# A change to a kernel

A Trainium2 kernel in raw Bass. Each change is traced through the code before it is run; then its result is given, and at the end why.

## The inputs

From the reference program:

~~~python
kernel_name = 'mk_seq_postln_d4_jaxref_r8_ac17f0'
~~~

The reference program's inputs, by name, type and shape:

~~~text
L0_attn_x: float32 [8, 256, 128]
L0_attn_ig_w: float32 [8, 16, 16]
L0_attn_ig_b: float32 [8, 16]
L0_attn_ag_w: float32 [8, 16, 16]
L0_attn_ag_b: float32 [8, 16]
L0_attn_a_param: float32 [128]
L0_ffn_wqkv: float32 [2, 128, 1536]
L0_ffn_q_scale: float32 [2, 64]
L0_ffn_k_scale: float32 [2, 64]
L0_ffn_wo: float32 [2, 512, 128]
L0_ffn_ln_g: float32 [2, 128]
L0_ffn_ln_b: float32 [2, 128]
L0_ffn_w1: float32 [2, 128, 682]
L0_ffn_b1: float32 [2, 682]
L0_ffn_w2: float32 [2, 341, 128]
L0_ffn_b2: float32 [2, 128]
L1_attn_W_in: float32 [128, 512]
L1_attn_conv_w: float32 [256, 1, 4]
L1_attn_conv_b: float32 [256]
L1_attn_W_xproj: float32 [256, 33]
L1_attn_w_dt: float32 [256]
L1_attn_b_dt: float32 [256]
L1_attn_A_log: float32 [256, 16]
L1_attn_D_param: float32 [256]
L1_attn_W_out: float32 [256, 128]
L1_ffn_w_router: float32 [128, 32]
L1_ffn_w_gate: float32 [32, 128, 128]
L1_ffn_w_up: float32 [32, 128, 128]
L1_ffn_w_down: float32 [32, 128, 128]
L2_attn_la_wqs: float32 [16, 128, 64]
L2_attn_la_wks: float32 [16, 128, 64]
L2_attn_la_wvs: float32 [16, 128, 64]
L2_attn_la_pw: float32 [1024, 128]
L2_attn_la_pb: float32 [128]
L2_attn_la_g: float32 [128]
L2_attn_la_b: float32 [128]
L2_attn_lf_w1: float32 [128, 512]
L2_attn_lf_b1: float32 [512]
L2_attn_lf_w2: float32 [512, 128]
L2_attn_lf_b2: float32 [128]
L2_attn_lf_g: float32 [128]
L2_attn_lf_b: float32 [128]
L2_attn_sa_wqs: float32 [16, 128, 64]
L2_attn_sa_wks: float32 [16, 128, 64]
L2_attn_sa_wvs: float32 [16, 128, 64]
L2_attn_sa_pw: float32 [1024, 128]
L2_attn_sa_pb: float32 [128]
L2_attn_sa_g: float32 [128]
L2_attn_sa_b: float32 [128]
L2_attn_pf_w1: float32 [128, 512]
L2_attn_pf_b1: float32 [512]
L2_attn_pf_w2: float32 [512, 128]
L2_attn_pf_b2: float32 [128]
L2_attn_pf_g: float32 [128]
L2_attn_pf_b: float32 [128]
L2_ffn_router_w: float32 [8, 128]
L2_ffn_rg: float32 [8, 128, 512]
L2_ffn_ru: float32 [8, 128, 512]
L2_ffn_rd: float32 [8, 512, 128]
L2_ffn_sg: float32 [128, 1024]
L2_ffn_su: float32 [128, 1024]
L2_ffn_sd: float32 [1024, 128]
L3_attn_w_qkv: float32 [128, 384]
L3_attn_w_o: float32 [128, 128]
L3_attn_log_xi: float32 [16]
L3_ffn_weight: float32 [128, 128]
L3_ffn_alpha: float32 [1]
L3_ffn_bias: float32 [128]
~~~

## The kernel

This version passes the check below. Parts that the changes do not touch are left out, as marked.

~~~python
from collections import namedtuple
from contextlib import ExitStack
import numpy as np
import concourse.bass as bass
from concourse import mybir
F32 = mybir.dt.float32
I32 = mybir.dt.int32
BF16 = mybir.dt.bfloat16
ALU = mybir.AluOpType
ACT = mybir.ActivationFunctionType
AX = mybir.AxisListType
P = 128
B, L, D = 8, 256, 128
T = B * L
NT = T // P
TPB = L // P
# ... lines 17 to 54 left out
def tables():
# ... lines 56 to 84 left out
    out["trash"] = SLOTS + p[:, None] + P * np.arange(2 * NT)[None]
# ... lines 86 to 118 left out
def norm_pool(pool, s, n, i):
    norm_rstd(pool, s, n, i)
    if n.keep:
        pool.wait_ge(s.xn_ready.sem, s.xn_ready.at(i, 1))
        settle(pool, s)
        pool.tensor_copy(n.x_tok[:, bass.ds(i * L, L)], n.xn[:, :, :].rearrange("p t d -> p (t d)"))\
# ... lines 125 to 140 left out
def norm_buffers(ctx, nc, net, keep=False, in_psum=True):
    sb = lambda name, shape: ctx.enter_context(nc.sbuf_tensor(net.name(name), shape, F32))
    return group(st=sb("n_st", [P, TPB, 6]), mv=sb("n_mv", [P, TPB, 2]), ve=sb("n_ve", [P, TPB]),
                           rstd=sb("n_rstd", [P, TPB]), xn=sb("n_xn", [P, TPB, D]), neghalf=net.neghalf, eps=net.eps,
                           ident=net.tab("ident"), x_tok=net.x_tok, keep=keep, in_psum=in_psum)
# ... lines 146 to 153 left out
def stage_load(nc, net, io):
    s = open_stage(nc, net.pool, "xT_ps:4 xT_done:4 zero:1 in16:1 const:1 blocks0:1")
    with nc.Block() as block:
        @block.sync
        def _(sp):
            sp.dma_start(net.x_tok[:, :].rearrange("p (t d) -> p t d", d=D),
                         io["L0_attn_x"].rearrange("b (t p) d -> p (b t) d", p=P)).then_inc(net.ld_x, 16)
            sp.dma_start(net.tabs[:, :], io["tables"]).then_inc(net.ld_x, 16)
            wi, wa, bi, ba, ap_ = net.gates
            for dst, name in ((bi, "L0_attn_ig_b"), (ba, "L0_attn_ag_b")):
                sp.dma_start(dst[:, :], io[name].rearrange("h (w o) -> (h w) o", o=1)).then_inc(net.ld_a, 16)
            sp.dma_start(ap_[:, :], io["L0_attn_a_param"].rearrange("(w o) -> w o", o=1)).then_inc(net.ld_a, 16)
            sp.wait_ge(s.blocks0.sem, s.blocks0.at(0, 1))
            H, W = io["L0_attn_ig_w"].shape[0:2]
            for dst, name in ((wi, "L0_attn_ig_w"), (wa, "L0_attn_ag_w")):
                for h in range(H):
                    sp.dma_start(dst[h * W:(h + 1) * W, h * W:(h + 1) * W], io[name][h]).then_inc(net.ld_a, 16)
# ... lines 171 to 188 left out
        def _(pe):
            pe.wait_ge(net.ld_x, 32)
            for g in range(4):
                for t in range(4):
                    k = 4 * g + t
                    last = pe.transpose(net.bank[g][:, t * P:(t + 1) * P], net.x_tok[:, k * P:(k + 1) * P], net.tab("ident"))
                last.then_inc(s.xT_ps.sem, 1)
    close_stage(nc, net.pool)
def stage_recurrence(nc, net, io):
    with ExitStack() as ctx:
        sb = lambda name, shape: ctx.enter_context(nc.sbuf_tensor(net.name(name), shape, F32))
# ... lines 200 to 204 left out
        n = norm_buffers(ctx, nc, net)
# ... lines 206 to 210 left out
        with nc.Block() as block:
            @block.sync
            def _(sp):
                with nc.allow_non_contiguous_dma(reason="a few hundred biases, one to a partition"):
                    for dst, src in net.loads_sp:
                        sp.dma_start(dst, src).then_inc(net.ld_w, 16)
                for dst, src in net.loads_moe:
                    sp.dma_start(dst, src).then_inc(net.ld_moe, 16)
                for buf in net.slots:
                    for k in range(SLOTS // 512):
                        sp.dma_start(buf[k * 512:(k + 1) * 512, :].rearrange("(p r) d -> p (r d)", p=P), net.zero[:, :]).then_inc(net.zeroed, 16)
# ... lines 222 to 257 left out
            def _(act):
# ... lines 259 to 276 left out
                def copy_h(i, p):
                    settle(act, s)
                    act.activation(z[:, p, :], gx[:, bass.ds(i * L, L)], ACT.Copy).then_inc(s.z_ready.sem, 1)
# ... lines 280 to 282 left out
                with act.Fori(0, B // 2 - 1) as j:
                    for p in range(2):
# ... lines 285 to 287 left out
                        norm_act(act, s, i, net.bank[2][:, 0:L], net.xT[:, bass.ds(i * L, L)])
                for i in (B - 2, B - 1):
                    norm_act(act, s, i, net.bank[2][:, 0:L], net.xT[:, bass.ds(i * L, L)])
# ... lines 291 to 326 left out
def stage_local_attention(nc, net, io, l, src, dst):
    with ExitStack() as ctx:
        sb = lambda name, shape: ctx.enter_context(nc.sbuf_tensor(net.name(name), shape, F32))
        sb16 = lambda name, shape: ctx.enter_context(nc.sbuf_tensor(net.name(name), shape, BF16))
# ... lines 331 to 366 left out
        with nc.Block() as block:
            @block.sync
            def _(sp):
                for j, nm in enumerate(("L0_ffn_q_scale", "L0_ffn_k_scale")):
                    sp.dma_start(qsb[:, j, :], io[nm][l].partition_broadcast(P)).then_inc(net.ld_s, 16)
                net.ld_s_count += 32
                def middle(i, p):
                    sp.wait_ge(s.v_ready.sem, s.v_ready.at(i, TPB))
                    sp.dma_start(v[0:WIN, p, 2, :, :], v[WIN:P, p, 0, :, :]).then_inc(s.v_mid.sem, 16)
                    sp.dma_start(v[WIN:P, p, 2, :, :], v[0:WIN, p, 1, :, :]).then_inc(s.v_mid.sem, 16)
                with sp.Fori(0, B // 2) as j:
# ... lines 378 to 567 left out
            def _(act):
                act.wait_ge(s.clear.sem, s.clear.at(0, 1))
                def shift(i, p):
                    settle(act, s)
                    act.activation(hT[0:D // 2, p, :], src[0:D // 2, bass.ds(i * L, L)], ACT.Copy)
                    act.activation(hT[D // 2:D, p, 1:L], src[D // 2:D, bass.ds(i * L, L - 1)], ACT.Copy).then_inc(s.h_built.sem, 1)
# ... lines 574 to 639 left out
            def _(dve):
# ... lines 641 to 675 left out
                def add(i):
                    dve.wait_ge(s.y_ready.sem, s.y_ready.at(i, 1))
                    dve.tensor_tensor(dst[:, bass.ds(i * L, L)], O[0][:, 0:L], src[:, bass.ds(i * L, L)], ALU.add).then_inc(s.x_updated.sem, 1)
# ... lines 679 to 708 left out
def stage_gated_mlp(nc, net, io, l, x, final):
    with ExitStack() as ctx:
        sb = lambda name, shape: ctx.enter_context(nc.sbuf_tensor(net.name(name), shape, F32))
# ... lines 712 to 715 left out
        norms = lambda k: group(st=sb(k + "_st", [P, NT, 6]), mv=sb(k + "_mv", [P, NT, 2]), ve=sb(k + "_ve", [P, NT]), rstd=sb(k + "_rstd", [P, NT]))
# ... lines 717 to 894 left out
def stage_scan_inputs(nc, net, io, xc, sz):
    with ExitStack() as ctx:
        sb = lambda name, shape: ctx.enter_context(nc.sbuf_tensor(net.name(name), shape, F32))
# ... lines 898 to 900 left out
        with nc.Block() as block:
# ... lines 902 to 905 left out
            def _(pe):
                pe.wait_ge(net.ld_w, net.w_ready)
                with pe.Fori(0, B) as i:
                    for m in range(4):
                        read = s.xp_ready if m < 2 else s.sz_ready
                        pe.wait_ge(read.sem, read.at(i, 0))
                        pe.matmul(net.bank[m][:, 0:L], net.w_in[:, m * P:(m + 1) * P], net.xT[:, bass.ds(i * L, L)],
                                  start=True, stop=True).then_inc(s.xz.sem, 1)
            @block.scalar
            def _(act):
                with act.Fori(0, B) as i:
                    for c in range(2):
                        act.wait_ge(s.xz.sem, s.xz.at(i, c + 3))
                        act.activation(sz[:, c, bass.ds(i * L, L)], net.bank[2 + c][:, 0:L], ACT.Silu).then_inc(s.sz_ready.sem, 1)
                    for c in range(2):
                        act.wait_ge(s.taps.sem, s.taps.at(i, 2 * (NCONV - 1) + c + 1))
                        act.activation(xc[:, c, bass.ds(i * L, L)], acc[:, c, :], ACT.Silu).then_inc(s.xc_ready.sem, 1)
# ... lines 923 to 944 left out
def stage_scan(nc, net, io, xc, sz):
    with ExitStack() as ctx:
        sb = lambda name, shape, dt=F32: ctx.enter_context(nc.sbuf_tensor(net.name(name), shape, dt))
# ... lines 948 to 951 left out
        n = norm_buffers(ctx, nc, net, keep=True)
# ... lines 953 to 979 left out
        with nc.Block() as block:
            @block.gpsimd
            def _(pool):
# ... lines 983 to 1002 left out
                def batch(i, behind):
                    for k in range(NS):
# ... lines 1005 to 1008 left out
                        pool.tensor_tensor(dB[:, k % R, :, :], dx[:, :, bass.ds(i * L, L)], both(b_rows[:, k % R, :]), ALU.mult)\
# ... lines 1010 to 1017 left out
            def _(pe):
# ... lines 1019 to 1057 left out
                def batch(i, behind):
                    for k in range(NS):
                        if behind or k >= R:
                            pe.wait_ge(s.readout.sem, s.readout.at(i, k - R + 1))
                        tok = bass.ds(i * L, L)
# ... lines 1063 to 1078 left out
            def _(act):
# ... lines 1080 to 1115 left out
                def keep(i):
                    norm_act(act, s, i, y_bank[:, L:2 * L], net.xT[:, bass.ds(i * L, L)])
                    act.activation(n.x_tok[:, bass.ds(i * L, L)], n.xn[:, :, :].rearrange("p t d -> p (t d)"), ACT.Copy).then_inc(s.kept.sem, 1)
                def batch(i, behind):
                    for k in range(NS):
# ... lines 1121 to 1127 left out
                        for c in range(2):
                            act.activation(dA[k % 2][:, c, 1:L], delta[:, c, bass.ds(i * L + 1, L - 1)], ACT.Exp, scale=a_neg[:, c, k:k + 1])\
                                .then_inc(s.decay.sem, 1)
                        if k == 12:
                            act.wait_ge(s.y_ready.sem, s.y_ready.at(i, 0))
                            settle(act, s)
                            act.activation(xs[:, :], net.xT[:, bass.ds(i * L, L)], ACT.Copy).then_inc(s.xs_ready.sem, 1)
# ... lines 1135 to 1141 left out
            def _(dve):
# ... lines 1143 to 1194 left out
                def skip(i):
                    dve.wait_ge(s.summed.sem, s.summed.at(i, NS))
                    for c in range(2):
                        dve.scalar_tensor_tensor(y1[:, c, :], xc[:, c, bass.ds(i * L, L)], net.d_par[:, c:c + 1], sum_bank[:, c * L:(c + 1) * L],
                                                 ALU.mult, ALU.add).then_inc(s.y1_ready.sem, 1)
                def gate(i):
                    dve.wait_ge(s.y1_ready.sem, s.y1_ready.at(i, 2))
                    dve.wait_ge(s.y_ready.sem, s.y_ready.at(i, 0))
                    dve.tensor_tensor(y2[:, :, :], y1[:, :, :], sz[:, :, bass.ds(i * L, L)], ALU.mult).then_inc(s.y2_ready.sem, 1)
                def batch(i, behind):
                    for k in range(NS):
                        if behind or k >= 1:
                            scan(i, k - 1)
                        if behind or k >= 2:
                            read(i, k - 2, behind)
                        if behind and k == 3:
                            skip(i - 1)
                        if behind and k == 4:
                            gate(i - 1)
                        if behind and k == 9:
                            norm_stats(dve, s, n, i - 1, y)
                        if behind and k == 12:
                            norm_apply(dve, s, n, i - 1, y)
                batch(0, False)
                with dve.Fori(1, B) as i:
                    batch(i, True)
                scan(B - 1, NS - 1)
                read(B - 1, NS - 2)
                read(B - 1, NS - 1)
                skip(B - 1)
# ... lines 1225 to 1230 stand in the diff
    link(dve.tensor_tensor(eq, probs, wide(best), ALU.is_ge))
    link(dve.tensor_tensor(eq, eq, iota, ALU.mult))
    link(dve.tensor_reduce(index, eq, AX.X, ALU.min))
    link(dve.tensor_tensor(hot, iota, wide(index), ALU.is_equal))
def running_count(dve, link, net, pre, within, totals, n):
    link(dve.memset(pre[:, 0, :], 0.0))
    for t in range(1, NT):
        link(dve.tensor_tensor(pre[:, t, :], pre[:, t - 1, :], totals[:, t - 1, :], ALU.add))
    link(dve.tensor_tensor(pre[:, :, :], pre[:, :, :], within, ALU.add))
def slots_of(dve, link, b, pre, hot, index, trash, capacity, scatter, gather, accepted):
    link(dve.tensor_tensor(b.tmp, pre, hot, ALU.mult))
    link(dve.tensor_reduce(b.pos, b.tmp, AX.X, ALU.add))
    link(dve.tensor_scalar(accepted, b.pos, float(capacity), None, ALU.is_le))
    link(dve.scalar_tensor_tensor(b.slot, index, float(capacity), b.pos, ALU.mult, ALU.add))
    link(dve.tensor_scalar(b.slot, b.slot, float(64 * capacity - 1), None, ALU.add))
    link(dve.tensor_tensor(b.kept, b.slot, accepted, ALU.mult))
    link(dve.tensor_copy(gather, b.kept))
    link(dve.tensor_tensor(b.slot, b.slot, trash, ALU.subtract))
    link(dve.tensor_tensor(b.slot, b.slot, accepted, ALU.mult))
    link(dve.tensor_tensor(b.slot, b.slot, trash, ALU.add))
    link(dve.tensor_copy(scatter, b.slot))
def stage_switch_experts(nc, net, io):
    with ExitStack() as ctx:
        sb = lambda name, shape, dt=F32: ctx.enter_context(nc.sbuf_tensor(net.name(name), shape, dt))
        prob, eq, hot, pre = (sb(k, [P, NT, E1]) for k in ("prob", "equal", "hot", "pre"))
        top, tot, inv, gate, index, acc, pos, slot, kept = (sb(k, [P, NT]) for k in (
            "top", "total", "inv", "gate", "index", "accepted", "pos", "slot", "kept"))
        scatter, gather = sb("scatter", [P, NT], I32), sb("gather", [P, NT], I32)
        KT = SLOTS // P
        rows, rowsT = sb("rows", [P, KT, D]), sb("rowsT", [P, SLOTS])
        act_g, hid = sb("act_g", [P, 2, 4 * C1]), sb("hid", [P, 2, 4 * C1])
        y, yg = sb("y", [P, E1, D]), sb("y_token", [P, NT, D])
        st, mv, root, rstd = sb("n_st", [P, NT, 6]), sb("n_mv", [P, NT, 2]), sb("n_root", [P, NT]), sb("n_rstd", [P, NT])
        xn = sb("n_xn", [P, 2, TPB, D])
        STEPS = E1 // 4
        GROUPS, COPIES, RING = 15, 14, 5
        s = open_stage(nc, net.pool, f"v:80 logits:1 fold_ps:{2 * GROUPS} fold_sb:{2 * COPIES} w_res:2 shifted:1 exp:1 hot:1 counts:1 slots:1 rowsT_ps:5 rowsT:5 g_ps:{STEPS} u_ps:{STEPS} "
                       f"silu:{STEPS} hid:{STEPS} y_ps:{STEPS} y_sb:{STEPS} doubled:4 combined:{NT} stats:{NT} agg:{B} root:{B} rstd:{B} "
                       f"xn_ready:{B} xnT_ready:{B} x_updated:{B}")
        arrived = [ctx.enter_context(nc.semaphore(net.name("rows_in"))) for _ in range(B)]
        bank = net.bank
        b3 = lambda k: bank[k][:, :].rearrange("p (t e) -> p t e", e=E1)
        wide = lambda ap: ap.unsqueeze(2).to_broadcast([P, NT, E1])
        iota = net.tab("iota32").unsqueeze(1).to_broadcast([P, NT, E1])
        moved, stored = net.moved, net.stored
        plain = lambda ap: ap.rearrange("d h k -> d (h k)")
        given = [ap for ap, *_ in net.loads2[0:10]]
        heads = [(plain(q), plain(k), plain(v), p) for q, k, v, p, _ in (given[0:5], given[5:10])]
        by_head = lambda ap: ap.rearrange("p (h d) -> p h d", d=D)
        scores_w = [(by_head(q), by_head(k)) for q, k, v, p in heads]
        values_w = [(by_head(v), p) for q, k, v, p in heads]
        w_res = [net.zero[:, m * D:(m + 1) * D] for m in range(2)]
        y_flat = y[:, :, :].rearrange("p e d -> p (e d)")
        kept_at = lambda m, j: (3 * m + j) % 4 * AH * ADK
        turned = lambda m, j, c: y_flat[:, kept_at(m, j) + c * P:kept_at(m, j) + (c + 1) * P]
        fold_bank = lambda m, n: bank[3 + (GROUPS * m + n) % RING]
        def fold_free(eng, m, n):
            m, n = (m, n - RING) if n >= RING else (m - 1, n - RING + GROUPS)
            if m < 0:
                return
            if n == 10:
                eng.wait_ge(s.w_res.sem, s.w_res.at(0, m + 1))
            else:
                eng.wait_ge(s.fold_sb.sem, s.fold_sb.at(0, COPIES * m + (n + 1 if n < 10 else n)))
        with nc.Block() as block:
            def fold(pe, m):
                row = lambda h: slice(ADK * (h % 2), ADK * (h % 2) + ADK)
                for n in range(6):
                    j, b = n // 2, n % 2
                    fold_free(pe, m, n)
# ... lines 1301 to 1344 left out
            def _(pe):
                pe.wait_ge(net.ld_w, net.w_ready)
                for t in range(NT):
# ... lines 1348 to 1356 left out
                pe.wait_ge(net.rows_in, 16)
# ... lines 1358 to 1391 left out
            def _(act):
# ... lines 1393 to 1407 left out
                for g in range(4):
                    of = net.x_tok[:, g * 512:(g + 1) * 512]
# ... lines 1410 to 1420 left out
            def _(dve):
# ... lines 1422 to 1428 left out
                dve.tensor_tensor(prob[:, :, :], b3(0), wide(top[:, :]), ALU.subtract).then_inc(s.shifted.sem, 1)
                dve.wait_ge(s.exp.sem, s.exp.at(0, 1))
                link(dve.tensor_reduce(tot[:, :], prob[:, :, :], AX.X, ALU.add))
                link(dve.reciprocal(inv[:, :], tot[:, :]))
                link(dve.tensor_tensor(prob[:, :, :], prob[:, :, :], wide(inv[:, :]), ALU.mult))
                choose_first(dve, link, prob[:, :, :], iota, gate[:, :], eq[:, :, :], index[:, :], hot[:, :, :], E1)
                dve.nop().then_inc(s.hot.sem, 1)
                dve.wait_ge(s.counts.sem, s.counts.at(0, 1))
                running_count(dve, link, net, pre, b3(1), b3(2), E1)
                b = group(tmp=eq[:, :, :], pos=pos[:, :], slot=slot[:, :], kept=kept[:, :])
                slots_of(dve, link, b, pre[:, :, :], hot[:, :, :], index[:, :], net.tab("trash")[:, 0:NT], C1,
                         scatter[:, :], gather[:, :], acc[:, :])
                link(dve.tensor_tensor(gate[:, :], gate[:, :], acc[:, :], ALU.mult))
                dve.nop().then_inc(s.slots.sem, 1)
                dve.wait_ge(net.zeroed, net.zero_ready)
                for m in range(2):
                    dve.wait_ge(s.fold_ps.sem, s.fold_ps.at(0, GROUPS * m + 11))
                    dve.tensor_tensor(w_res[m], net.tab("ident"), fold_bank(m, 10)[:, 0:D], ALU.subtract).then_inc(s.w_res.sem, 1)
                for j in range(STEPS):
                    dve.wait_ge(s.silu.sem, s.silu.at(0, j + 1))
                    dve.wait_ge(s.u_ps.sem, s.u_ps.at(0, j + 1))
                    if j >= 2:
                        dve.wait_ge(s.y_ps.sem, s.y_ps.at(0, j - 1))
                    dve.tensor_tensor(hid[:, j % 2, :], act_g[:, j % 2, :], bank[2 + j % 2][:, 0:4 * C1], ALU.mult).then_inc(s.hid.sem, 1)
                def combine(i):
                    dve.wait_ge(arrived[i], 16 * TPB)
                    dve.wait_ge(s.doubled.sem, s.doubled.at(0, i // 2 + 1))
                    for t in range(TPB * i, TPB * (i + 1)):
                        dve.scalar_tensor_tensor(yg[:, t, :], yg[:, t, :], gate[:, t:t + 1], net.x_tok[:, t * P:(t + 1) * P], ALU.mult, ALU.add)\
                            .then_inc(s.combined.sem, 1)
                def statistics(i):
                    for t in range(TPB * i, TPB * (i + 1)):
                        dve.wait_ge(s.combined.sem, s.combined.at(0, t + 1))
                        dve.bn_stats(st[:, t, :], yg[:, t, :]).then_inc(s.stats.sem, 1)
                    for t in range(TPB * i, TPB * (i + 1)):
                        dve.wait_ge(s.stats.sem, s.stats.at(0, t + 1))
                        last = dve.bn_aggr(mv[:, t, :], st[:, t, :])
                    last.then_inc(s.agg.sem, 1)
                def normalise(i):
                    of = slice(TPB * i, TPB * (i + 1))
                    dve.wait_ge(s.root.sem, s.root.at(0, i + 1))
                    dve.reciprocal(rstd[:, of], root[:, of]).then_inc(s.rstd.sem, 1)
                    dve.wait_ge(s.rstd.sem, s.rstd.at(0, i + 1))
                    if i >= 2:
                        dve.wait_ge(s.xnT_ready.sem, s.xnT_ready.at(0, i - 1))
                    for t in range(TPB * i, TPB * (i + 1)):
                        last = dve.tensor_scalar(xn[:, i % 2, t % TPB, :], yg[:, t, :], mv[:, t, 0:1], rstd[:, t:t + 1], ALU.subtract, ALU.mult)
                    last.then_inc(s.xn_ready.sem, 1)
                for i in range(B):
                    combine(i)
                    if i >= 1:
                        normalise(i - 1)
                    statistics(i)
                normalise(B - 1)
            @block.gpsimd
            def _(pool):
# ... lines 1485 to 1494 stand in the diff
            def _(sp):
                with nc.allow_non_contiguous_dma(reason="biases, one to a partition"):
                    for to, of, done in net.loads2:
                        sp.dma_start(to, of).then_inc(done, 16)
                sp.wait_ge(moved, 16 * NT)
                sp.dma_start(rows[:, :, :], net.slots[0][0:SLOTS, :].rearrange("(k p) d -> p k d", p=P)).then_inc(net.rows_in, 16)
                sp.wait_ge(s.y_sb.sem, s.y_sb.at(0, STEPS))
                sp.dma_start(net.slots_out[0].rearrange("(e c) d -> c e d", c=C1), y[0:C1, :, :]).then_inc(stored, 16)
    close_stage(nc, net.pool)
def stage_mha(nc, net, w, mask, src, dst, load=()):
    with ExitStack() as ctx:
        sb = lambda name, shape: ctx.enter_context(nc.sbuf_tensor(net.name(name), shape, F32))
        K = 4
        TURNS = T // (K * P)
        BL = P // NL
        HW = AH * NL
        RING = 6 * K
        halves = lambda ap: ap.rearrange("p (h d) -> p h d", d=D)
        scores_w, values_w = (halves(w.q[:, :]), halves(w.k[:, :])), (halves(w.v[:, :]), w.p)
        qk_w = lambda h: scores_w[h // 8][:, h % 8, :]
        vp_w = lambda h: values_w[h // 8][:, h % 8, :]
        w_res = net.zero[:, 0:D] if mask is None else net.zero[:, D:2 * D]
        U, Z = sb("U", [P, 2, AH, P]), sb("Z", [P, AH, P])
        xs, x_tok = sb("xs", [P, K, P]), sb("x_rows", [P, 2, D])
        S, A = sb("prob", [P, AH, NL]), sb("probT", [P, 2, HW])
        top, tot, inv = sb("top", [P, AH]), sb("total", [P, AH]), sb("inv", [P, AH])
        st, mv, ve, rstd, xn = sb("st", [P, 6]), sb("mv", [P, 2, 2]), sb("ve", [P, 2]), sb("rstd", [P, 2]), sb("xn", [P, 2, D])
        s = open_stage(nc, net.pool, f"settled:0 xs_ready:{K} ring_ps:{RING} ring:{RING} "
                       f"scored:{K} masked:{K} top:{K} shifted:{K} exped:{K} total:{K} inv:{K} prob:{K} probT:{K} "
# ... lines 1524 to 1538 left out
        with nc.Block() as block:
            @block.sync
            def _(sp):
                with nc.allow_non_contiguous_dma(reason="biases, one to a partition, and a small router"):
                    for to, of, done in load:
                        sp.dma_start(to, of).then_inc(done, 16)
# ... lines 1545 to 1553 left out
            def _(pe):
# ... lines 1555 to 1577 left out
                def turn(i, first, last):
                    if first:
                        ring(i, -1, first, last)
                    for k in range(K):
# ... lines 1582 to 1593 left out
                        for b in range(BL):
                            blk = slice(NL * b, NL * (b + 1))
                            pe.matmul(bank[4 + b][:, :], x_tok[blk, k % 2, :], A[blk, k % 2, :], start=True, stop=True).then_inc(s.z_ps.sem, 1)
# ... lines 1597 to 1602 left out
            def _(act):
                def load_x(i, k):
                    settle(act, s)
                    act.activation(xs[:, k % K, :], src[:, bass.ds(i * K * P + k * P, P)], ACT.Copy).then_inc(s.xs_ready.sem, 1)
                def ring(i, here):
                    for n, what, m, g in here:
                        act.wait_ge(s.ring_ps.sem, s.ring_ps.at(i, n + 1))
                        if what == "n":
                            settle(act, s)
                            act.activation(dst[:, bass.ds(i * K * P + m * P, P)], bank[n % 2][:, 0:P], ACT.Identity,
                                           scale=w.g[:, :], bias=w.b[:, :]).then_inc(s.ring.sem, 1)
                        elif g == 0:
                            act.activation(x_tok[:, m % 2, :], bank[n % 2][:, 0:P], ACT.Copy).then_inc(s.ring.sem, 1)
# ... lines 1616 to 1681 left out
def stage_relu_mlp(nc, net, w, x, final, order, order_to):
    with ExitStack() as ctx:
        sb = lambda name, shape: ctx.enter_context(nc.sbuf_tensor(net.name(name), shape, F32))
# ... lines 1685 to 1687 left out
        norms = lambda k: group(st=sb(k + "_st", [P, NT, 6]), mv=sb(k + "_mv", [P, NT, 2]), ve=sb(k + "_ve", [P, NT]), rstd=sb(k + "_rstd", [P, NT]))
# ... lines 1689 to 1702 left out
        with nc.Block() as block:
# ... lines 1704 to 1718 left out
            def _(pe):
# ... lines 1720 to 1753 left out
                def turn_end(b):
# ... lines 1755 to 1757 left out
                    for t in range(TPB):
                        last = pe.transpose(zT[:, tok(t)], net.x_tok[:, b * L + t * P:b * L + (t + 1) * P], ident)
# ... lines 1760 to 1806 left out
            def _(dve):
# ... lines 1808 to 1827 left out
                def turn(t, real):
# ... lines 1829 to 1833 left out
                    if final and real(t - 3):
                        apply(t - 3, end, s_end, z_bank, lambda k: net.x_tok[:, tok(k)])
# ... lines 1836 to 1843 left out
    close_stage(nc, net.pool)
def stage_top2_experts(nc, net, io):
    with ExitStack() as ctx:
        sb = lambda name, shape, dt=F32: ctx.enter_context(nc.sbuf_tensor(net.name(name), shape, dt))
        st, mv, root, rstd = sb("n_st", [P, NT, 6]), sb("n_mv", [P, NT, 2]), sb("n_root", [P, NT]), sb("n_rstd", [P, NT])
        prob, rest, eq, hot1, hot2, pre = (sb(k, [P, NT, E2]) for k in ("prob", "rest", "equal", "hot1", "hot2", "pre"))
        (top, tot, inv, p1, p2, i1, i2, acc1, acc2, pos, slot, kept, ms, rms) = (sb(k, [P, NT]) for k in (
            "top", "total", "inv", "p1", "p2", "index1", "index2", "acc1", "acc2", "pos", "slot", "kept", "mean_sq", "rms"))
        scatter, gather = sb("scatter", [P, 2, NT], I32), sb("gather", [P, 2, NT], I32)
        sq = sb("square", [P, D])
        KT = SLOTS // P
        rows, rowsT = sb("rows", [P, KT, D]), sb("rowsT", [P, SLOTS])
        FC = IR // P
        act_g, hid = sb("act_g", [P, 2, C2]), sb("hid", [P, 2, FC, C2])
        yg1, yg2 = sb("y_first", [P, NT, D]), sb("y_second", [P, NT, D])
        y = sb("y", [P, 2, 3, D])
        SC = IS // P
        sgate, shid = sb("shared_gate", [P, 2, L]), sb("shared_hid", [P, 2, SC, L])
        shared = sb("shared", [P, NT, D])
        HALF, EARLY = B // 2, B - 1
        MS = [(0, P), (P, P), (2 * P, C2 - 2 * P)]
        s = open_stage(nc, net.pool, f"v:120 logits:1 squares:{NT} mean:1 rms:1 shifted:1 exp:1 hot:1 counts:1 slots:2 rowsT_ps:5 rowsT:5 "
                       f"g_ps:{E2 * FC} u_ps:{E2 * FC} silu:{E2 * FC} hid:{E2 * FC} y_ps:{E2} y_sb:{E2} "
                       f"sg_ps:{SC} su_ps:{SC} s_silu:{SC} s_hid:{SC} shared_ps:1 shared:1 first:{NT} both:{NT} stats:{NT} agg:{B} root:2 rstd:2 "
                       f"xn_ready:{B} xnT_ready:{B} x_updated:{B}")
        arrived = [ctx.enter_context(nc.semaphore(net.name("rows_in"))) for _ in range(B)]
        bank = net.bank
        b3 = lambda k: bank[k][:, 0:NT * E2].rearrange("p (t e) -> p t e", e=E2)
        wide = lambda ap: ap.unsqueeze(2).to_broadcast([P, NT, E2])
        iota = net.tab("iota32")[:, 0:E2].unsqueeze(1).to_broadcast([P, NT, E2])
        rg, ru = (net.moe_w[k][:, :, :].rearrange("p e f -> p (e f)").rearrange("p (e i) -> p e i", e=E2) for k in range(2))
        rd = net.moe_w[2][:, :, :].rearrange("p (e c) d -> p e c d", e=E2)
        moved, stored = net.moved2, net.stored2
        with nc.Block() as block:
            gate_bank, up_bank = (lambda c: bank[3 + c % 2]), (lambda c: bank[5 + c % 2])
            def down(pe, e):
                pe.wait_ge(s.hid.sem, s.hid.at(0, FC * (e + 1)))
                if e >= 1:
                    pe.wait_ge(s.y_sb.sem, s.y_sb.at(0, e))
                for m, (at, w) in enumerate(MS):
                    for c in range(FC):
                        last = pe.matmul(bank[4][0:w, m * P:(m + 1) * P], hid[:, e % 2, c, at:at + w], rd[:, e, c, :], start=(c == 0), stop=(c == FC - 1))
                last.then_inc(s.y_ps.sem, 1)
            @block.tensor
            def _(pe):
                pe.wait_ge(net.ld_w3, net.w3_ready)
                for t in range(NT):
                    last = pe.matmul(bank[0][:, t * E2:(t + 1) * E2], net.xT[:, t * P:(t + 1) * P], net.router2[:, :], start=True, stop=True)
                last.then_inc(s.logits.sem, 1)
                pe.wait_ge(s.hot.sem, s.hot.at(0, 1))
                flat = eq[:, :, :].rearrange("p t e -> p (t e)")
                pe.matmul(bank[1][:, 0:NT * E2], net.tab("tri"), flat, start=True, stop=True)
                pe.matmul(bank[2][:, 0:NT * E2], net.tab("ones"), flat, start=True, stop=True).then_inc(s.counts.sem, 1)
                def shared_down(i):
                    pe.wait_ge(s.s_hid.sem, s.s_hid.at(i, SC))
                    pe.wait_ge(s.shared.sem, s.shared.at(i, 0))
                    for t in range(TPB):
                        tok = slice(t * P, (t + 1) * P)
# ... lines 1902 to 1915 left out
                pe.wait_ge(net.rows_in, 32)
# ... lines 1917 to 1942 left out
            def copy_y(act, e):
                act.wait_ge(s.y_ps.sem, s.y_ps.at(0, e + 1))
                if e >= 2:
                    act.wait_ge(stored[e % 2], 16 * 2 * (e // 2))
# ... lines 1947 to 1949 left out
            def _(act):
                for t in range(NT):
                    act.activation(sq[:, :], net.x_tok[:, t * P:(t + 1) * P], ACT.Square, accum_out=ms[:, t:t + 1]).then_inc(s.squares.sem, 1)
# ... lines 1953 to 1997 left out
            def _(dve):
# ... lines 1999 to 2003 left out
                dve.wait_ge(s.squares.sem, s.squares.at(0, NT))
# ... lines 2005 to 2024 left out
                for k, (hot, index, acc, p) in enumerate(((hot1, i1, acc1, p1), (hot2, i2, acc2, p2))):
                    slots_of(dve, link, b, pre[:, :, :], hot[:, :, :], index[:, :], net.tab("trash")[:, k * NT:(k + 1) * NT], C2,
                             scatter[:, k, :], gather[:, k, :], acc[:, :])
                    link(dve.tensor_tensor(p[:, :], p[:, :], inv[:, :], ALU.mult))
                    link(dve.tensor_tensor(p[:, :], p[:, :], acc[:, :], ALU.mult))
                    dve.nop().then_inc(s.slots.sem, 1)
                def shared_batch(i):
                    for c in range(SC):
                        dve.wait_ge(s.s_silu.sem, s.s_silu.at(i, c + 1))
                        dve.wait_ge(s.su_ps.sem, s.su_ps.at(i, c + 1))
                        if i >= 2:
                            dve.wait_ge(s.shared_ps.sem, s.shared_ps.at(i - 1, 0))
                        dve.tensor_tensor(shid[:, i % 2, c, :], sgate[:, c % 2, :], up_bank(c)[:, 0:L], ALU.mult).then_inc(s.s_hid.sem, 1)
                for i in range(HALF):
                    shared_batch(i)
                for e in range(E2):
                    for c in range(FC):
                        j = FC * e + c
                        dve.wait_ge(s.silu.sem, s.silu.at(0, j + 1))
                        dve.wait_ge(s.u_ps.sem, s.u_ps.at(0, j + 1))
                        if e >= 2:
                            dve.wait_ge(s.y_ps.sem, s.y_ps.at(0, e - 1))
                        dve.tensor_tensor(hid[:, e % 2, c, :], act_g[:, j % 2, :], bank[2 + j % 2][:, 0:C2], ALU.mult).then_inc(s.hid.sem, 1)
                def combine(i):
                    dve.wait_ge(arrived[i], 32 * TPB)
                    dve.wait_ge(s.shared.sem, s.shared.at(i, 1))
                    for t in range(TPB * i, TPB * (i + 1)):
                        dve.scalar_tensor_tensor(yg1[:, t, :], yg1[:, t, :], p1[:, t:t + 1], shared[:, t, :], ALU.mult, ALU.add).then_inc(s.first.sem, 1)
                    for t in range(TPB * i, TPB * (i + 1)):
                        dve.wait_ge(s.first.sem, s.first.at(0, t + 1))
                        dve.scalar_tensor_tensor(yg1[:, t, :], yg2[:, t, :], p2[:, t:t + 1], yg1[:, t, :], ALU.mult, ALU.add).then_inc(s.both.sem, 1)
                    for t in range(TPB * i, TPB * (i + 1)):
                        dve.wait_ge(s.both.sem, s.both.at(0, t + 1))
                        dve.bn_stats(st[:, t, :], yg1[:, t, :]).then_inc(s.stats.sem, 1)
                    for t in range(TPB * i, TPB * (i + 1)):
                        dve.wait_ge(s.stats.sem, s.stats.at(0, t + 1))
                        last = dve.bn_aggr(mv[:, t, :], st[:, t, :])
                    last.then_inc(s.agg.sem, 1)
                def inverse(k, first, end):
                    of = slice(TPB * first, TPB * end)
                    dve.wait_ge(s.root.sem, s.root.at(0, k + 1))
                    dve.reciprocal(rstd[:, of], root[:, of]).then_inc(s.rstd.sem, 1)
                    dve.wait_ge(s.rstd.sem, s.rstd.at(0, k + 1))
                def normalise(i):
                    for t in range(TPB * i, TPB * (i + 1)):
                        last = dve.tensor_scalar(yg2[:, t, :], yg1[:, t, :], mv[:, t, 0:1], rstd[:, t:t + 1], ALU.subtract, ALU.mult)
                    last.then_inc(s.xn_ready.sem, 1)
                shared_batch(HALF)
                combine(0)
                shared_batch(HALF + 1)
                combine(1)
                combine(2)
                shared_batch(HALF + 2)
                combine(3)
                combine(4)
                shared_batch(HALF + 3)
                combine(5)
                combine(6)
                inverse(0, 0, EARLY)
                for i in range(4):
                    normalise(i)
                combine(B - 1)
                for i in range(4, EARLY):
                    normalise(i)
                inverse(1, EARLY, B)
                normalise(B - 1)
            @block.gpsimd
            def _(pool):
                pool.wait_ge(s.mean.sem, s.mean.at(0, 1))
                pool.tensor_tensor(rms[:, :], ms[:, :], net.neghalf[:, 0:NT], ALU.pow).then_inc(s.rms.sem, 1)
                pool.wait_ge(net.zeroed, net.zero_ready)
# ... lines 2096 to 2101 stand in the diff
                    pool.wait_ge(half, 16 * 2 * E2 // 2)
# ... lines 2103 to 2108 stand in the diff
            def _(sp):
                sp.wait_ge(moved, 16 * 2 * NT)
                sp.dma_start(rows[:, :, :], net.slots[1][0:SLOTS, :].rearrange("(k p) d -> p k d", p=P)).then_inc(net.rows_in, 16)
                for e in range(E2):
                    sp.wait_ge(s.y_sb.sem, s.y_sb.at(0, e + 1))
                    at = e * C2
                    sp.dma_start(net.slots_out[1][at:at + 2 * P, :].rearrange("(k p) d -> p k d", p=P), y[:, e % 2, 0:2, :]).then_inc(stored[e % 2], 16)
                    sp.dma_start(net.slots_out[1][at + 2 * P:at + C2, :], y[0:C2 - 2 * P, e % 2, 2, :]).then_inc(stored[e % 2], 16)
    close_stage(nc, net.pool)
def stage_decayed_attention(nc, net, io):
    with ExitStack() as ctx:
        sb = lambda name, shape: ctx.enter_context(nc.sbuf_tensor(net.name(name), shape, F32))
        sb16 = lambda name, shape: ctx.enter_context(nc.sbuf_tensor(net.name(name), shape, BF16))
        n = norm_buffers(ctx, nc, net)
        W, CH, HR = 32, RH // HPG, RDH // 2
        SPAN = L + P
        xi, rate = sb("xi", [P, RH]), sb("rate", [P, RH // 2])
        qk = sb("qk_wide", [P, TPB, 2, RH, W])
        prod = sb("prod", [P, 4, 8, 2, HR])
        q16, k16 = (sb16(k, [P, CH, L]) for k in ("q16", "k16"))
        v = sb("v", [P, 2, TPB, RH, W])
        free = net.moe_w[2][:, :, :].rearrange("p e f -> p (e f)").rearrange("p (k c t) -> p k c t", k=4, c=CH)
        qT, kT = [free[:, k] for k in (0, 1)], [free[:, k] for k in (2, 3)]
        top, top16 = sb("top", [P, TPB, HPG, CH]), sb16("top16", [P, TPB, HPG, CH])
        top_parts, top_row = sb("top_parts", [P, TPB, HPG, W]), sb16("minus_top", [P, SPAN])
        pick = sb16("pick", [P, CH])
        prob = sb("prob", [P, CH, HPG, SPAN])
# ... lines 2136 to 2154 left out
        with nc.Block() as block:
            @block.sync
            def _(sp):
                sp.dma_start(xi[:, :], io["L3_attn_log_xi"].partition_broadcast(P)).then_inc(net.ld_xi, 16)
                w, alpha, bias = ternary_inputs(net)
                sp.dma_start(w, io["L3_ffn_weight"]).then_inc(net.ld_t, 16)
                sp.dma_start(alpha, io["L3_ffn_alpha"].partition_broadcast(P)).then_inc(net.ld_t, 16)
                sp.dma_start(bias, io["L3_ffn_bias"].rearrange("(o d) -> o d", o=1)).then_inc(net.ld_t, 16)
# ... lines 2163 to 2355 left out
            def _(act):
# ... lines 2357 to 2388 left out
                def run(i, p, ahead, behind):
# ... lines 2390 to 2401 left out
                    if behind:
                        norm_act(act, s, i - 1, xnT_bank, net.xT[:, bass.ds((i - 1) * L, L)])
# ... lines 2404 to 2507 left out
def stage_ternary(nc, net, io, out):
    with ExitStack() as ctx:
        sb = lambda name, shape: ctx.enter_context(nc.sbuf_tensor(net.name(name), shape, F32))
# ... lines 2511 to 2513 left out
        st, mv, ve, rstd = sb("n_st", [P, NT, 6]), sb("n_mv", [P, NT, 2]), sb("n_ve", [P, NT]), sb("n_rstd", [P, NT])
# ... lines 2515 to 2520 left out
        with nc.Block() as block:
            @block.sync
            def _(sp):
                each = B // PARTS
                for k in range(PARTS):
                    sp.wait_ge(s.xn_ready.sem, s.xn_ready.at(0, each * (k + 1)))
                    sp.dma_start(out[each * k:each * (k + 1)].rearrange("b (t p) d -> p (b t) d", p=P),
                                 net.x_tok[:, each * k * L:each * (k + 1) * L].rearrange("p (t d) -> p t d", d=D)).then_inc(net.out_done, 16)
                sp.wait_ge(net.out_done, 16 * PARTS)
# ... lines 2530 to 2557 left out
            def _(dve):
# ... lines 2559 to 2581 left out
                def apply(b):
                    dve.wait_ge(s.rstd.sem, s.rstd.at(0, b + 1))
                    for t in tiles(b):
                        last = dve.tensor_scalar(net.x_tok[:, tok(t)], y_bank(b)[:, tok(t % TPB)], mv[:, t, 0:1], rstd[:, t:t + 1], ALU.subtract, ALU.mult)
# ... lines 2586 to 2592 left out
def network(nc, io, out):
    at, width = table_layout()
    with ExitStack() as ctx:
        sb = lambda name, shape: ctx.enter_context(nc.sbuf_tensor(name, shape, F32))
        net = Shared()
        net.count = 0
        def name(base):
            net.count += 1
            return f"{base}_{net.count}"
        net.name = name
        net.tabs = sb("tabs", [P, width])
        net.tab = lambda n: net.tabs[:, at[n][0]:at[n][0] + at[n][1]]
        net.xT, net.x_tok = sb("xT", [P, T]), sb("x_tok", [P, T])
        net.neghalf, net.eps = sb("neghalf", [P, 64]), sb("eps", [P, 64])
        net.ident16, net.lmask16, net.cmask16 = (ctx.enter_context(nc.sbuf_tensor(k, [P, w], BF16)) for k, w in (
            ("ident16", P), ("lmask16", L + P), ("cmask16", L + P)))
        net.pick16 = ctx.enter_context(nc.sbuf_tensor("pick16", [P, PART], BF16))
        net.bank = [ctx.enter_context(nc.psum_tensor(f"bank{k}", [P, 512], F32)) for k in range(8)]
        sem = lambda name: ctx.enter_context(nc.semaphore(name))
        net.ld_x, net.ld_w, net.ld_moe, net.ld_a, net.out_done = (sem(n) for n in ("ld_x", "ld_w", "ld_moe", "ld_a", "out_done"))
        net.pool = [sem(f"stage_signal_{k}") for k in range(60)]
        net.loads_sp, net.loads_moe = [], []
        net.ld_s, net.ld_s_count = sem("ld_s"), 0
        net.xw = sb("x_work", [P, T])
# ... lines 2617 to 2626 left out
        net.small = lambda key, l: small[key, l][:, :]
        net.w_in, net.w_out, net.w_xproj = sb("w_in", [P, 2 * DIN]), sb("w_out", [P, 2, D]), sb("w_xproj", [P, 2, XP])
        net.conv_w, net.conv_b, net.w_dt = sb("conv_w", [P, 2, NCONV]), sb("conv_b", [P, 2]), sb("w_dt", [1, DIN])
        net.b_dt, net.a_log, net.d_par = sb("b_dt", [P, 2]), sb("a_log", [P, 2, NS]), sb("d_par", [P, 2])
# ... lines 2631 to 2637 left out
        net.w_router = sb("w_router", [P, E1])
        net.loads_sp.append((net.w_router[:, :], io["L1_ffn_w_router"]))
        net.moe_w = [sb(f"moe_w{k}", [P, E1, P]) for k in range(3)]
        net.loads_moe = [(net.moe_w[k][:, :, :], io[nm].rearrange("e h f -> h e f"))
                         for k, nm in enumerate(("L1_ffn_w_gate", "L1_ffn_w_up", "L1_ffn_w_down"))]
        net.moved, net.stored, net.fetched, net.rows_in, net.zeroed = (sem(k) for k in ("moved", "stored", "fetched", "rows_in", "zeroed"))
        net.slots = [nc.dram_tensor(f"slots{k}", [SLOTS + (k + 1) * T, D], F32, kind="Internal").ap() for k in range(2)]
        net.slots_out = [nc.dram_tensor(f"slots_out{k}", [SLOTS, D], F32, kind="Internal").ap() for k in range(2)]
        net.zero = sb("zero", [P, 512])
        net.loads2, net.loads3 = [], []
        net.ld_w2, net.ld_w3, net.moved2, net.fetched2, net.ld_xi, net.ld_t = (
            sem(k) for k in ("ld_w2", "ld_w3", "moved2", "fetched2", "ld_xi", "ld_t"))
        net.stored2 = [sem(f"stored2_{k}") for k in range(2)]
        net.zero_ready = 16 * 2 * (SLOTS // 512)
        first_layer = ExitStack()
        fb = lambda name, shape: first_layer.enter_context(nc.sbuf_tensor(name, shape, F32))
        net.wqkv = [fb(f"wqkv{l}", [P, 3 * INNER]) for l in range(DEPTH)]
        net.wo = [fb(f"wo{l}", [P, INNER // P, D]) for l in range(DEPTH)]
# ... lines 2656 to 2658 left out
        net.gates = [fb(k, [P, P]) for k in ("ig_blocks", "ag_blocks")] + [fb(k, [P, 1]) for k in ("ig_b", "ag_b", "a_par")]
        net.w1 = [fb(f"w1_{l}", [P, 2 * HID]) for l in range(DEPTH)]
        net.w2 = [fb(f"w2_{l}", [P, len(HCH), D]) for l in range(DEPTH)]
# ... lines 2662 to 2665 left out
        net.w_ready = 16 * len(net.loads_sp)
# ... lines 2667 to 2673 left out
        with ExitStack() as scope:
            xc, sz = (scope.enter_context(nc.sbuf_tensor(k, [P, 2, T], F32)) for k in ("xc", "silu_z"))
            stage_scan_inputs(nc, net, io, xc, sz)
            stage_scan(nc, net, io, xc, sz)
        net.router2, net.sg, net.su, net.sd = sb("router2", [P, E2]), sb("sg", [P, IS]), sb("su", [P, IS]), sb("sd", [P, IS // P, D])
        net.w_qkv3, net.w_o3 = sb("w_qkv3", [P, 3 * D]), sb("w_o3", [P, D])
# ... lines 2680 to 2694 left out
def second_weights(nc, net, io, scope):
    sb = lambda name, shape: scope.enter_context(nc.sbuf_tensor(name, shape, F32))
# ... lines 2697 to 2703 left out
        for to, nm in ((m.q, "_wqs"), (m.k, "_wks"), (m.v, "_wvs")):
# ... lines 2705 to 2713 left out
    net.loads2 = [(a, b, net.ld_w2) for a, b in net.loads2]
    net.w2_ready = 16 * len(net.loads2)
    f = "L2_ffn_"
    flat = lambda k: net.moe_w[k][:, :, :].rearrange("p e f -> p (e f)").rearrange("p (e i) -> p e i", e=E2)
    net.loads3 = [(flat(0), io[f + "rg"].rearrange("e h i -> h e i")), (flat(1), io[f + "ru"].rearrange("e h i -> h e i")),
                  (net.moe_w[2][:, :, :], io[f + "rd"].rearrange("e (c p) d -> p (e c) d", p=P)),
                  (net.router2[:, :], io[f + "router_w"].rearrange("e h -> h e")),
                  (net.sg[:, :], io[f + "sg"]), (net.su[:, :], io[f + "su"]),
                  (net.sd[:, :, :], io[f + "sd"].rearrange("(c p) d -> p c d", p=P)),
                  (net.w_qkv3[:, :], io["L3_attn_w_qkv"]), (net.w_o3[:, :], io["L3_attn_w_o"])]
    net.loads3 = [(a, b, net.ld_w3) for a, b in net.loads3]
    net.w3_ready = 16 * len(net.loads3)
# ... lines 2726 to 2738 left out
def kernel(**inputs):
# ... lines 2740 to 2746 left out
    given["tables"] = _np.concatenate(list(tables().values()), axis=1)
# ... lines 2748 to 2755 left out
~~~

## The check

Each version is built for the chip and then run in the instruction-level simulator with its race detector on. The run must end, and the outputs must be finite and agree with the reference within bounds. A version can fail by a data race, a semaphore race, a deadlock, NaN or inf, wrong values, a read of memory that it has not written, or a refusal by the build. The simulator fills memory that was never written with NaN and refuses most reads of bytes that still belong to an earlier tile.

## Change 1, to the kernel above

~~~diff
--- before.py
+++ after.py
@@ -1225,6 +1225,7 @@
                 gate(B - 1)
                 norm_dve(dve, s, n, B - 1, y)
     close_stage(nc, net.pool)
+OPEN = 2
 def choose_first(dve, link, probs, iota, best, eq, index, hot, n):
     wide = lambda ap: ap.unsqueeze(2).to_broadcast([P, NT, n])
     link(dve.tensor_reduce(best, probs, AX.X, ALU.max))
@@ -1485,10 +1486,14 @@
                 pool.wait_ge(s.slots.sem, s.slots.at(0, 1))
                 pool.wait_ge(net.zeroed, net.zero_ready)
                 for t in range(NT):
+                    if t >= OPEN:
+                        pool.wait_ge(moved, 16 * (t - OPEN + 1))
                     pool.indirect_dma_start(net.slots[0], bass.IndirectOffsetOnAxis(ap=scatter[:, t:t + 1], axis=0),
                                             net.x_tok[:, t * P:(t + 1) * P], None).then_inc(moved, 16)
                 pool.wait_ge(stored, 16)
                 for t in range(NT):
+                    if t >= OPEN:
+                        pool.wait_ge(arrived[(t - OPEN) // TPB], 16 * ((t - OPEN) % TPB + 1))
                     pool.indirect_dma_start(yg[:, t, :], None, net.slots_out[0],
                                             bass.IndirectOffsetOnAxis(ap=gather[:, t:t + 1], axis=0)).then_inc(arrived[t // TPB], 16)
             @block.sync
@@ -2096,6 +2101,9 @@
                 for k in range(2):
                     pool.wait_ge(s.slots.sem, s.slots.at(0, k + 1))
                     for t in range(NT):
+                        n = NT * k + t
+                        if n >= OPEN:
+                            pool.wait_ge(moved, 16 * (n - OPEN + 1))
                         pool.indirect_dma_start(net.slots[1], bass.IndirectOffsetOnAxis(ap=scatter[:, k, t:t + 1], axis=0),
                                                 net.x_tok[:, t * P:(t + 1) * P], None).then_inc(moved, 16)
                 for half in stored:
@@ -2103,6 +2111,9 @@
                 for i in range(B):
                     for k, to in enumerate((yg1, yg2)):
                         for t in range(TPB * i, TPB * (i + 1)):
+                            n = 2 * TPB * i + TPB * k + t % TPB - OPEN
+                            if n >= 0:
+                                pool.wait_ge(arrived[n // (2 * TPB)], 16 * (n % (2 * TPB) + 1))
                             pool.indirect_dma_start(to[:, t, :], None, net.slots_out[1],
                                                     bass.IndirectOffsetOnAxis(ap=gather[:, k, t:t + 1], axis=0)).then_inc(arrived[i], 16)
             @block.sync
~~~

### Trace

1. The hunks, in order.
- Hunk 1 adds the module constant `OPEN = 2` between two functions.
- Hunk 2 adds waits on `moved` before scatters t >= 2 into `net.slots[0]`, and waits on `arrived[...]` before gathers t >= 2 into `yg`.
- Hunk 3 adds waits on `moved` (`net.moved2`) before scatters n >= 2 into `net.slots[1]`.
- Hunk 4 adds waits on `arrived[n // (2 * TPB)]` before gathers into `yg1` and `yg2`.
No buffer, bank or shape changes.

2. Names. `OPEN` is read inside stage functions that run after module load, so it is defined. Does `OPEN` or `n` shadow something? In `stage_top2_experts` the gpsimd block's printed lines use `k`, `t`, `i`, `half`; no `n` is used as a norm group there. `n` is local to `_(pool)`, assigned before use in both loops.

3. Constants: B=8, L=256, P=128, so T=2048, NT=16, TPB=2.

4. Hunk 2, scatter. Trip t=0 and t=1: no wait. t=2: `pool.wait_ge(moved, 16 * 1)`, with two DMAs issued, maximum 32. t=8: wait 112 with eight issued, maximum 128. t=15: wait 224 with 15 issued, maximum 240. Each target is below what has been issued, so no hang.

5. Is the intermediate value a semaphore race? The Trainium skill's DMA page states that a DMA's 16 increments come from engines finishing independently, and that with two DMAs in flight on one semaphore, a wait for 16·(k+1) can pass before DMA k has landed, since DMA k+1's early increments fill the count. At t=2, DMAs 0 and 1 are both in flight on `moved`; value 16 can be reached by 9 increments of one and 7 of the other. So the wait `moved >= 16` can be met by different increments. With a window of one (wait for everything issued) the target would equal the issued total and be unambiguous; here it is one DMA short.

6. Does the old code already wait at partial counts? `sp.wait_ge(moved, 16 * NT)` waits for 256, the whole. `dve.wait_ge(arrived[i], 16 * TPB)` waits for 32, the whole of that semaphore. `pool.wait_ge(stored, 16)` follows one DMA. In the top-2 stage `moved` is awaited at 512 and `arrived[i]` at 64, also totals. `pool.wait_ge(half, 16 * 2 * E2 // 2)` is the total of each half of `stored`. ACT's `act.wait_ge(stored[e % 2], 16 * 2 * (e // 2))` counts complete pairs: the next DMA on that semaphore needs a later `y_sb`, which follows this wait. Every printed wait is thus at a point where no further increment can be in flight; the new ones are not.

6a. Could completion order between the two scatters rescue it? Both are issued from the same Pool queue, but the DMA page says nothing orders DMAs across the 16 engines, so completion is not FIFO. No rescue from queue order.

7. Hunk 2, gather. t=2: `arrived[0] >= 16`, with gathers 0 and 1 both on `arrived[0]` in flight: the same ambiguity. t=3: index 1, `arrived[0] >= 32`, its total, clean. t=4: n=2, `arrived[1] >= 16`, with gathers 2 and 3 in flight on it: ambiguous. t=15: index 13, `arrived[6] >= 32`, full. Even t waits on a half total, odd t on a total. All targets have been issued, so no hang.

8. Hunk 3. k=0,t=2: n=2, wait 16 with two outstanding. k=1,t=0: n=16, wait 240 with 16 issued (256). Last n=31: wait 480 with 31 issued (496). Values are reachable; ambiguity as in step 5.

9. Hunk 4. i=0,k=0,t=0: -2, skipped. i=0,k=1,t=2·0: n=0, `arrived[0] >= 16`, two in flight. i=1,k=0,t=2: 4+0+0-2=2, `arrived[0] >= 48`, with 64 issued. i=7,k=1,t=15: 28+2+1-2=29, `arrived[7] >= 32`, 48 issued. Index mapping is consistent with issue order; no hang.

10. Does any data depend on the weak waits? Rows of different tiles go to different slots or trash rows and gathers have separate destinations; the consumers still wait for totals. So values should hold, and the added Pool waits only lengthen the queue; Pool's earlier waits stand.

11. Weighing. Hang, indexing, space and values all close. The remaining fault is structural: `moved >= 16` at t=2 in the first experts stage, with two DMAs outstanding on one semaphore, where increments of either can satisfy it. The race detector should report this on every schedule, since nothing orders DMA 1's increments after the wait. Forecast: semaphore race, first at the scatter loop of `stage_switch_experts`.

Verdict before the run: it fails with a semaphore race (chance of passing: 12 in 100).

### Result

The version failed with a semaphore race.

~~~text
SemaphoreRace: Pool (I-8640) waits for semaphore $166 moved >= 16, which can be met by Pool (I-8634) (incremented it to 16) and also by Pool (I-8637) (incremented it to 32): on hardware the wait may pass after either.
~~~

## Trying a fix

Step 5 found it: I-8640 is the wait `moved >= 16` at t=2, I-8634 and I-8637 are scatters 0 and 1. Steps 7 to 9 hold the same slip. Each wait must count everything issued on its semaphore; waiting every `OPEN` DMAs still caps the flight at two.

~~~diff
--- before.py
+++ after.py
@@ -1487,12 +1487,12 @@
                 pool.wait_ge(net.zeroed, net.zero_ready)
                 for t in range(NT):
-                    if t >= OPEN:
-                        pool.wait_ge(moved, 16 * (t - OPEN + 1))
+                    if t >= OPEN and t % OPEN == 0:
+                        pool.wait_ge(moved, 16 * t)
                     pool.indirect_dma_start(net.slots[0], bass.IndirectOffsetOnAxis(ap=scatter[:, t:t + 1], axis=0),
                                             net.x_tok[:, t * P:(t + 1) * P], None).then_inc(moved, 16)
                 pool.wait_ge(stored, 16)
                 for t in range(NT):
-                    if t >= OPEN:
-                        pool.wait_ge(arrived[(t - OPEN) // TPB], 16 * ((t - OPEN) % TPB + 1))
+                    if t >= OPEN and t % OPEN == 0:
+                        pool.wait_ge(arrived[(t - 1) // TPB], 16 * ((t - 1) % TPB + 1))
                     pool.indirect_dma_start(yg[:, t, :], None, net.slots_out[0],
                                             bass.IndirectOffsetOnAxis(ap=gather[:, t:t + 1], axis=0)).then_inc(arrived[t // TPB], 16)
@@ -2103,6 +2103,6 @@
                     for t in range(NT):
                         n = NT * k + t
-                        if n >= OPEN:
-                            pool.wait_ge(moved, 16 * (n - OPEN + 1))
+                        if n >= OPEN and n % OPEN == 0:
+                            pool.wait_ge(moved, 16 * n)
                         pool.indirect_dma_start(net.slots[1], bass.IndirectOffsetOnAxis(ap=scatter[:, k, t:t + 1], axis=0),
                                                 net.x_tok[:, t * P:(t + 1) * P], None).then_inc(moved, 16)
@@ -2112,7 +2112,7 @@
                     for k, to in enumerate((yg1, yg2)):
                         for t in range(TPB * i, TPB * (i + 1)):
-                            n = 2 * TPB * i + TPB * k + t % TPB - OPEN
-                            if n >= 0:
-                                pool.wait_ge(arrived[n // (2 * TPB)], 16 * (n % (2 * TPB) + 1))
+                            n = 2 * TPB * i + TPB * k + t % TPB
+                            if n >= OPEN and n % OPEN == 0:
+                                pool.wait_ge(arrived[(n - 1) // (2 * TPB)], 16 * ((n - 1) % (2 * TPB) + 1))
                             pool.indirect_dma_start(to[:, t, :], None, net.slots_out[1],
                                                     bass.IndirectOffsetOnAxis(ap=gather[:, k, t:t + 1], axis=0)).then_inc(arrived[i], 16)
~~~

At t=2 the scatter wait becomes 32, with exactly two DMAs issued; later increments follow it in Pool's order. The first gathers wait for each `arrived` total of 32. The top-2 gathers wait for 32 at n=2 and 64 at n=4, again everything issued on that semaphore. No target exceeds the issued count, so none can hang. Consumers keep their totals and no semaphore is added. The remaining risk is an effect in left-out lines, which looks small. Chance of passing: 94 in 100.

The patched version passed the check.

The pass confirms the four patched waits together; none was tested alone, and the patched version was not run on a chip. The patch cures the fault and keeps at most two DMAs open. It gives up the sliding window: at t=2 Pool also waits for scatter 1, so pairs no longer overlap. "The first gathers wait for each `arrived` total of 32" is false for `arrived[7]`: Pool's last gather wait, at t=14, takes `arrived[6]`. "Each wait must count everything issued on its semaphore" is stricter than the rule: a DMA that a wait leaves out is also safe when it was issued only after the counted ones had completed.

## Why change 1 failed

The deciding rule is that an increment which a wait does not count is safe when it is ordered after the wait, or after the increments that the wait counted. The second scatter's increments are neither: Pool issues it before the wait, and by the Trainium skill's DMA page the engines finish independently.

Before the change these lines were protected because the printed waits on `moved` and `arrived` were all for totals, such as `sp.wait_ge(moved, 16 * NT)`.

On a chip the wait could pass early, but no data hangs on it: the rows are read after the totals, and the first kernel kept all 16 scatters open. An early pass would only loosen the throttle. That is a reading of the code, not run.

The trace in hindsight. Step 5 decided it, and step 6a removed the queue-order escape. Step 6 is false in "Every printed wait is thus at a point where no further increment can be in flight": `act.wait_ge(s.xz.sem, s.xz.at(i, c + 3))` with c=0 waits for the third of four matmul increments, and the fourth may be in flight. It holds for the DMA waits that step lists. Its "the new ones are not" is false for some of the added waits: the first gathers' waits at odd t, and the top-2 gathers' waits of 64, are for the whole total of their semaphore. The other numbers recount: 112 of 128, 224 of 240, 480 of 496, 48 of 64, 32 of 48. The failing run settles the first scatter wait; the same fault in the gathers and in the top-2 stage was not reached, and the patched version has neither.

To carry over. When a throttle is added to DMAs that share a semaphore, check at each wait every increment that the target does not count: it must be ordered after the wait, or after the increments that the target counts. Where the DMAs are issued with nothing between them, that means a target equal to everything issued on that semaphore so far.
